# A change to a kernel

A Trainium2 kernel in raw Bass. Each change is traced through the code before it is run; then its result is given, and at the end why.

## The inputs

From the reference program:

~~~python
kernel_name = 'mk_xattn_ffn_d2_seqx_r4_843b65'
~~~

The reference program's inputs, by name, type and shape:

~~~text
x: float32 [2, 512, 256]
ctx_1024: float32 [2, 1024, 256]
fside_Bx16xSxS2_0: float32 [2, 16, 512, 1024]
fside_SxS2_0: float32 [512, 1024]
mask_1x1xSxS2_bk1: bool [1, 1, 512, 1024]
mask_BxS2_bf0: bool [2, 1024]
L0_xattn_Wq: float32 [256, 256]
L0_xattn_bq: float32 [256]
L0_xattn_Wk: float32 [256, 256]
L0_xattn_bk: float32 [256]
L0_xattn_Wv: float32 [256, 256]
L0_xattn_bv: float32 [256]
L0_xattn_Wo: float32 [256, 256]
L0_xattn_bo: float32 [256]
L0_ffn_router_w: float32 [256, 8]
L0_ffn_w0_kernel: float32 [8, 256, 1368]
L0_ffn_w1_kernel: float32 [8, 256, 1368]
L0_ffn_wo_kernel: float32 [8, 1368, 256]
L1_xattn_Wq: float32 [256, 256]
L1_xattn_bq: float32 [256]
L1_xattn_Wk: float32 [256, 256]
L1_xattn_bk: float32 [256]
L1_xattn_Wv: float32 [256, 256]
L1_xattn_bv: float32 [256]
L1_xattn_Wo: float32 [256, 256]
L1_xattn_bo: float32 [256]
L1_ffn_conf_w: float32 [8, 256]
L1_ffn_conf_b: float32 [8]
L1_ffn_gate_w: float32 [8, 1024, 256]
L1_ffn_up_w: float32 [8, 1024, 256]
L1_ffn_down_w: float32 [8, 256, 1024]
L1_ffn_wealth: float32 [8]
~~~

## The kernel

This version passes the check below. Parts that the changes do not touch are left out, as marked.

~~~python
from contextlib import ExitStack, contextmanager
import concourse.bass as bass
from concourse import mybir
F32 = mybir.dt.float32
BF16 = mybir.dt.bfloat16
U8 = mybir.dt.uint8
U32 = mybir.dt.uint32
I32 = mybir.dt.int32
ALU = mybir.AluOpType
ACT = mybir.ActivationFunctionType
AX = mybir.AxisListType
P = 128
B, SQ, SK, D = 2, 512, 1024, 256
NH, DH = 16, 16
TOK = B * SQ
NT = TOK // P
DT = D // P
QT = SQ // P
KT = SK // P
HG = 4
# ... lines 21 to 24 left out
NS = 4
# ... lines 26 to 39 left out
class Prog:
    def __init__(self, nc, t):
        self.nc, self.t, self.sems = nc, t, []
    def sem(self, name):
        s = self.nc.alloc_semaphore(name=name)
        self.sems.append(s)
        return s
# ... lines 47 to 55 left out
    def sb(self, ctx, name, shape, dt):
        return ctx.enter_context(self.nc.sbuf_tensor(name, shape, dt))
# ... lines 58 to 60 left out
        both = self.V[0][:].rearrange("p k h d -> p (k h d)").rearrange("p (i t n) -> p i t n", i=2, t=DT)
        return both[:, 0], both[:, 1]
    def late_parts(self):
        low = self.K[0][:].rearrange("p s h k -> p (s h k)").rearrange("p (i t n) -> p i t n", i=2, t=DT)[:, 0]
# ... lines 65 to 71 left out
    def banks(self, ctx, name, n):
        return ctx.enter_context(self.nc.psum_tensor(name, [P, n, 512], F32))
# ... lines 74 to 94 left out
        self.pr, self.l, self.m = pr, l, m
        self.junk = pr.sb(c, f"junk{tag}", [P, 2, 512], F32)
        self.ps = pr.banks(c, f"s_ps{tag}", 2)
# ... lines 98 to 122 left out
def row_plan(before):
    after = [(u, j) for u in range(1, NU) for j in range(32)]
    plan = {(-1, 0): after[:before]}
    at = before
    for u in range(NU):
        for kt in range(KT):
# ... lines 129 to 132 left out
            at = max(at, n)
# ... lines 134 to 136 left out
class RowRing:
    BANKS = 3
    def __init__(self, pr, c, l, m, first, plan):
        self.pr, self.l, self.m, self.first = pr, l, m, first
        self.junk = pr.sb(c, f"junk{l}", [P, self.BANKS, 512], F32)
        self.ps = pr.banks(c, f"s_ps{l}", self.BANKS)
# ... lines 143 to 199 left out
    def turn(self, pe, u, c2):
        pe.wait_ge(self.cut_done, (u - self.first) * 2 + c2 + 1)
        self.free(pe, "turn", u, c2)
        out = self.ps[:, self.bank("turn", u, c2)].bitcast(BF16)
        for q in range(2 * QT):
            mm = pe.transpose(out[STACK:ROWS, q * P:(q + 1) * P], self.m.mpart[:, c2, q], self.pr.ident_bf[:])
        mm.then_inc(self.turned, 1)
    def write(self, act, u, c2):
# ... lines 208 to 210 left out
        self.pr.nc.scalar.activation(rows.rearrange("p o h q -> p (o h q)"),
                                     self.ps[:, self.bank("turn", u, c2)].bitcast(BF16)[STACK:ROWS],
                                     ACT.Copy).then_inc(self.row_done, 1)
# ... lines 214 to 228 left out
class FirstMax:
    def __init__(self, pr, c, m):
        self.pr, self.m = pr, m
        self.ps = c.enter_context(pr.nc.psum_tensor("m_ps_first", [P, 1024], BF16))
# ... lines 233 to 240 left out
    def turn(self, pe, c2):
        pe.wait_ge(self.cut_done, c2 + 1)
        if c2:
            pe.wait_ge(self.row_done, 1)
        for q in range(2 * QT):
            mm = pe.transpose(self.ps[STACK:ROWS, q * P:(q + 1) * P], self.m.mpart[:, c2, q], self.pr.ident_bf[:])
        mm.then_inc(self.turned, 1)
    def write(self, act, c2):
        act.wait_ge(self.turned, c2 + 1)
        self.pr.nc.scalar.activation(self.pr.Q[0][STACK:ROWS, 0, 2 * c2:2 * c2 + 2].rearrange("p h q -> p (h q)"),
                                     self.ps[STACK:ROWS, :], ACT.Copy).then_inc(self.row_done, 1)
def opening(pr, m):
    nc, t = pr.nc, pr.t
    with pr.stage() as c:
        ctxT = pr.sb(c, "ctxT", [P, DT, B * SK], F32)
# ... lines 256 to 269 left out
        var, root, rstd = (pr.sb(c, f"an0_{x}", [P, NT], F32) for x in ("var", "root", "rstd"))
        kq_ps = pr.banks(c, "kq_ps", 3)
        v_ps = pr.banks(c, "v_ps", 2)
        row = RowPass(pr, c, 0, m, "_first")
# ... lines 274 to 276 left out
        ahead = RouterAhead(pr, c, 0, m, turned_w, row.ps[:, 0], top_f32[:, 64:72], top_f32)
# ... lines 278 to 284 left out
        s_rstd, s_y, s_tr, s_yT = (pr.sem(f"an0_{x}") for x in ("rstd_done", "y", "tr", "yT"))
        ready, hi_done, rest_done = pr.sem("kq_ready"), pr.sem("kq_hi_done"), pr.sem("kq_rest_done")
        full_done, drest_done = pr.sem("kq_full_done"), pr.sem("kq_drest_done")
# ... lines 288 to 293 left out
        NA = 8
# ... lines 295 to 306 left out
        with nc.Block() as block:
            @block.sync
            def _(sp):
                def tokens(i):
                    sp.dma_start(pr.x[:, i * NT // 2:(i + 1) * NT // 2],
# ... lines 312 to 318 stand in the diff
                sp.wait_ge(const_done, 2)
# ... lines 320 to 325 left out
                sp.dma_start(wv[:], t["wvT0"].rearrange("(t p) n -> p t n", p=P)).then_inc(wv_in, 16)
# ... lines 327 to 333 stand in the diff
                    sp.wait_ge(lo_done, n + 1)
# ... lines 335 to 342 left out
                sp.wait_ge(k_out[0][0], 48)
# ... lines 344 to 349 stand in the diff
                k_stack(pr, sp, 0, 0, 1)
# ... lines 351 to 366 left out
            def _(pool):
# ... lines 368 to 378 left out
                def low(n):
                    if n < NA:
# ... lines 381 to 391 stand in the diff
                       allow_small_or_imprecise_dtypes=True)
                for n in range(NA, NC):
                    pool.wait_ge(full_done, n - NA + 1)
                    pool.wait_ge(hi_done, n + 1)
                    pool.wait_ge(lo_done, n - 2)
                    g.tensor_tensor(rest[:, n % 3], full[:, n % 2], part(n, 0), ALU.subtract).then_inc(drest_done, 1)
                    if n > NA:
                        low(n - 1)
                    if n == NA + 2:
                        top.cut(pool, row, 0)
                low(NC - 1)
                pool.wait_ge(v_kept, NV // 2 - OWN)
                g.tensor_tensor(m.vals[:, OWN:NV // 2], m.vals[:, OWN:NV // 2],
# ... lines 405 to 412 stand in the diff
                    kind, dt, ch = cells[n]
                    w, src = (wk, ctxT) if kind == "k" else (wq, pr.yT)
                    for k in ks:
                        if k == 0:
# ... lines 417 to 422 left out
                            if 3 <= n < NA + 3:
                                pe.wait_ge(rest_done, n - 2)
                            elif n >= NA + 3:
                                pe.wait_ge(full_done, n - 2 - NA)
                                pe.wait_ge(hi_done, n - 2)
                        mm = pe.matmul(kq_ps[:, n % 3], w[:, k, dt * P:(dt + 1) * P],
# ... lines 429 to 431 left out
                def turn(half):
                    for j in range(2):
                        pe.wait_ge(s_y, 4 * half + 2 * j + 2)
                        if half:
                            pe.wait_ge(s_yT, j + 1)
                        for i in range(2):
                            for k in range(DT):
                                mm = pe.transpose(v_ps[:, j, (k * 2 + i) * P:(k * 2 + i + 1) * P],
                                                  pr.y[:, 4 * half + 2 * j + i, k * P:(k + 1) * P], pr.ident[:])
                        mm.then_inc(s_tr, 1)
                def value(n):
# ... lines 443 to 448 left out
                    for k in range(DT):
                        mm = pe.matmul(v_ps[:, n % 2, 0:D], ctxT[:, k, n * P:(n + 1) * P], wv[:, k],
# ... lines 451 to 453 left out
                for n in range(24):
                    pe.transpose(kq_ps[:, 2, 0:P], pr.ident[:], pr.ident[:])
                cell(0)
                turn(0)
                cell(1)
                cell(2)
                turn(1)
# ... lines 461 to 467 left out
                value(1)
# ... lines 469 to 475 stand in the diff
                pe.wait_ge(ahead.wn_done, 1)
                pe.wait_ge(pr.load[0][0], 16 * N_DMA)
                for r in range(NC - NA):
                    jobs = jobs_of(r)
                    row.scores(pe, jobs[:2])
                    cell(NA + r, (0,))
                    row.scores(pe, jobs[2:4])
                    cell(NA + r, (1,))
                    row.scores(pe, jobs[4:])
                    value(OWN + r)
                    if r == 1:
                        ahead.new_part(pe)
                for r in range(4):
# ... lines 489 to 493 left out
                    if r == 1:
# ... lines 495 to 506 stand in the diff
                act.dma_start(wk_raw, t["wkT0"].rearrange("(t p) n -> p t n", p=P)).then_inc(wk_in, 16)
                bias_in(act, bk, t["bk0"], wk_in)
                for i in range(4):
                    cols = slice(i * 512, (i + 1) * 512)
                    act.dma_start(ctxT[:, :, cols],
                                  t["ctxT"][:, cols].rearrange("(t p) n -> p t n", p=P)).then_inc(ctx_in[i], 16)
                def deviation(half):
                    act.wait_ge(s_var, half + 1)
                    h = slice(half * NT // 2, (half + 1) * NT // 2)
                    a.activation(root[:, h], var[:, h], ACT.Sqrt).then_inc(s_root, 1)
                def turned_out(j):
                    act.wait_ge(s_tr, j + 1)
                    a.activation(pr.yT[:, :, 2 * j * P:2 * (j + 1) * P],
                                 v_ps[:, j % 2].rearrange("p (k n) -> p k n", k=DT), ACT.Copy).then_inc(s_yT, 1)
                def high(n):
# ... lines 522 to 524 left out
                    a.activation(part(n, 0), kq_ps[:, n % 3], ACT.Identity, bias=bias(n)).then_inc(hi_done, 1)
                def whole(n):
                    if n >= NA + 2:
                        act.wait_ge(drest_done, n - NA - 1)
                    a.activation(full[:, n % 2], kq_ps[:, n % 3], ACT.Identity, bias=bias(n)).then_inc(full_done, 1)
                def middle(n):
                    if n < NA:
                        act.wait_ge(rest_done, n + 1)
                    else:
                        act.wait_ge(drest_done, n - NA + 1)
                    a.activation(part(n, 1), rest[:, n % 3], ACT.Copy).then_inc(mid_done, 1)
                act.wait_ge(wk_in, 48)
                a.activation(by_inner(wk[:]), by_head(wk_raw), ACT.Copy).then_inc(wk_done, 1)
# ... lines 538 to 559 left out
                ahead.keep_scalar(act)
                act.wait_ge(m_in, 32)
                a.activation(m.bias_hi[:], mcol[:].bitcast(U8), ACT.Copy, scale=-BIG)
                act.wait_ge(wq_done, 2)
                def value_kept(n):
                    act.wait_ge(v_ready, n + 1)
                    a.activation(m.vals[:, n], v_ps[:, n % 2, 0:D], ACT.Copy).then_inc(v_kept, 1)
                for n in range(NA, NC):
                    high(n)
                    whole(n)
                    if n > NA:
# ... lines 571 to 577 stand in the diff
                    if n == 2 * OWN + 4:
# ... lines 579 to 584 stand in the diff
                v = nc.vector
                def statistics(half):
                    h = slice(half * NT // 2, (half + 1) * NT // 2)
# ... lines 588 to 594 left out
                    v.tensor_scalar(var[:, h], mv[:, h, 1], EPS, None, ALU.add).then_inc(s_var, 1)
                def scale(half):
                    h = slice(half * NT // 2, (half + 1) * NT // 2)
                    dve.wait_ge(s_root, half + 1)
                    v.reciprocal(rstd[:, h], root[:, h]).then_inc(s_rstd, 1)
                    dve.wait_ge(s_rstd, 5 * half + 1)
                    v.tensor_tensor(root[:, h], rstd[:, h], rstd[:, h], ALU.mult).then_inc(s_rstd, 1)
                    dve.wait_ge(s_rstd, 5 * half + 2)
                    v.tensor_tensor(root[:, h], root[:, h], var[:, h], ALU.mult).then_inc(s_rstd, 1)
                    dve.wait_ge(s_rstd, 5 * half + 3)
                    v.tensor_scalar(root[:, h], root[:, h], -0.5, 1.5, ALU.mult, ALU.add).then_inc(s_rstd, 1)
                    dve.wait_ge(s_rstd, 5 * half + 4)
                    v.tensor_tensor(rstd[:, h], rstd[:, h], root[:, h], ALU.mult).then_inc(s_rstd, 1)
                def normalise(half):
                    dve.wait_ge(s_rstd, 5 * half + 5)
                    for i in range(half * NT // 2, (half + 1) * NT // 2):
                        v.tensor_scalar(pr.y[:, i], pr.x[:, i], mv[:, i, 0:1], rstd[:, i:i + 1],
                                        ALU.subtract, ALU.mult).then_inc(s_y, 1)
                def remainder(n):
                    dve.wait_ge(hi_done, n + 1)
# ... lines 615 to 632 left out
                for n in range(2, NA):
                    remainder(n)
                ahead.centre(dve)
# ... lines 636 to 643 left out
class RouterAhead:
    def __init__(self, pr, c, l, m, junk, turn_ps, sum_ps, out_ps):
        self.pr, self.l, self.m = pr, l, m
        self.wo_T, self.bo_T = junk[:, 0], junk[:, 1, 0:DT * P]
        self.turn_ps, self.sum_ps, self.out_ps = turn_ps, sum_ps, out_ps
        self.bo_col = pr.sb(c, f"bo_col{l}", [P, DT], F32)
# ... lines 650 to 656 stand in the diff
        t = self.pr.t
        eng.dma_start(self.pr.rw[:], t[("router", "confT")[self.l]].rearrange("(t p) e -> p t e", p=P)
                      ).then_inc(self.rw_in, 16)
    def load_output(self, eng):
        t = self.pr.t
        eng.dma_start(self.m.wo[:, :, 0:D], t[f"woT{self.l}"].rearrange("(t p) n -> p t n", p=P)).then_inc(self.wt_in, 16)
        for k in range(DT):
            eng.dma_start(self.bo_col[:, k:k + 1], t[f"bo{self.l}"][k * P:(k + 1) * P].unsqueeze(1)).then_inc(self.bc_in, 16)
    def total(self, pe):
        pe.wait_ge(self.rw_in, 16)
        for k in range(DT):
            mm = pe.matmul(self.sum_ps, self.pr.ones[:], self.pr.rw[:, k], start=(k == 0), stop=(k == DT - 1))
        mm.then_inc(self.sum_ready, 1)
    def turn(self, pe):
        pe.wait_ge(self.wt_in, 16)
        for k in range(DT):
            for n in range(DT):
# ... lines 674 to 686 stand in the diff
        for k in range(DT):
            for n in range(DT):
                pe.matmul(self.out_ps[:, 72 + 8 * k:80 + 8 * k], self.wo_T[:, (k * DT + n) * P:(k * DT + n + 1) * P],
                          pr.wc[:, n], start=(n == 0), stop=(n == DT - 1))
        pe.wait_ge(self.bn_done, DT)
# ... lines 692 to 698 stand in the diff
        self.pr.nc.vector.scalar_tensor_tensor(out=self.pr.wc[:], in0=self.sum_ps.unsqueeze(1).broadcast_to([P, DT, 8]),
                                               scalar=-1.0 / D, in1=self.pr.rw[:],
                                               op0=ALU.mult, op1=ALU.add).then_inc(self.wc_done, 1)
    def keep(self, dve):
        dve.wait_ge(self.wt_ready, 1)
        self.pr.nc.vector.tensor_copy(self.wo_T, self.turn_ps).then_inc(self.wn_done, 1)
    def keep_scalar(self, act):
        act.wait_ge(self.wt_ready, 1)
        self.pr.nc.scalar.activation(self.wo_T, self.turn_ps, ACT.Copy).then_inc(self.wn_done, 1)
    def spread(self, pool):
        pool.wait_ge(self.bc_in, 16 * DT)
# ... lines 710 to 726 stand in the diff
        g.tensor_tensor(xw[:], xw[:], self.out[:, 88:96].unsqueeze(1).broadcast_to([P, NT, 8]),
                        ALU.add).then_inc(self.fin, 1)
        pool.wait_ge(self.fin, 3)
class NormSteps:
    def __init__(self, pr, c, tag):
        self.pr, self.tag = pr, tag
        self.mv = pr.sb(c, f"{tag}_mv", [P, NT, 2], F32)
        self.rstd = pr.sb(c, f"{tag}_rstd", [P, NT], F32)
        self.var = pr.sb(c, f"{tag}_var", [P, NT], F32)
        self.root = pr.sb(c, f"{tag}_root", [P, NT], F32)
        self.s_var, self.s_root = pr.sem(f"{tag}_var_done"), pr.sem(f"{tag}_root_done")
        self.s_mv, self.s_rstd = (pr.sem(f"{tag}_{x}") for x in ("mv", "rstd"))
        self.s_y, self.s_tr, self.s_yT = (pr.sem(f"{tag}_{x}") for x in ("y", "tr", "yT"))
    def vector(self, dve):
        nc, pr = self.pr.nc, self.pr
# ... lines 742 to 746 left out
    def spread_of(self, dve, between):
        nc, pr = self.pr.nc, self.pr
# ... lines 749 to 751 left out
        nc.vector.tensor_scalar(self.var[:], self.mv[:, :, 1], EPS, None, ALU.add).then_inc(self.s_var, 1)
        between()
        self.scales(dve)
    def scales(self, dve):
        nc, pr = self.pr.nc, self.pr
        dve.wait_ge(self.s_var, 1)
        dve.wait_ge(self.s_root, 1)
        nc.vector.reciprocal(self.rstd[:], self.root[:]).then_inc(self.s_rstd, 1)
        dve.wait_ge(self.s_rstd, 1)
        nc.vector.tensor_tensor(self.root[:], self.rstd[:], self.rstd[:], ALU.mult).then_inc(self.s_rstd, 1)
        dve.wait_ge(self.s_rstd, 2)
        nc.vector.tensor_tensor(self.root[:], self.root[:], self.var[:], ALU.mult).then_inc(self.s_rstd, 1)
        dve.wait_ge(self.s_rstd, 3)
        nc.vector.tensor_scalar(self.root[:], self.root[:], -0.5, 1.5, ALU.mult, ALU.add).then_inc(self.s_rstd, 1)
        dve.wait_ge(self.s_rstd, 4)
        nc.vector.tensor_tensor(self.rstd[:], self.rstd[:], self.root[:], ALU.mult).then_inc(self.s_rstd, 1)
        dve.wait_ge(self.s_rstd, 5)
    def rows(self, i):
        nc, pr = self.pr.nc, self.pr
        nc.vector.tensor_scalar(pr.y[:, i], pr.x[:, i], self.mv[:, i, 0:1], self.rstd[:, i:i + 1],
                                ALU.subtract, ALU.mult).then_inc(self.s_y, 1)
    def root_of(self, act):
        act.wait_ge(self.s_var, 1)
        self.pr.nc.scalar.activation(self.root[:], self.var[:], ACT.Sqrt).then_inc(self.s_root, 1)
    def pool(self, pool):
        pool.wait_ge(self.s_mv, NT)
        self.pr.nc.gpsimd.tensor_scalar(self.var[:], self.mv[:, :, 1], EPS, None, ALU.add).then_inc(self.s_var, 1)
    def tensor(self, pe, ps, use=None):
# ... lines 780 to 792 left out
    def scalar(self, act, ps, between=None):
        act.wait_ge(self.s_var, 1)
        self.pr.nc.scalar.activation(self.root[:], self.var[:], ACT.Sqrt).then_inc(self.s_root, 1)
        if between:
            between()
        for j in range(NT // 2):
            act.wait_ge(self.s_tr, j + 1)
            self.pr.nc.scalar.activation(self.pr.yT[:, :, 2 * j * P:2 * (j + 1) * P],
                                         ps[:, j % 2].rearrange("p (k n) -> p k n", k=DT),
                                         ACT.Copy).then_inc(self.s_yT, 1)
# ... lines 803 to 806 left out
def bias_in(eng, dst, src, done):
    for i in range(2):
        at = slice(i * HG * DH, (i + 1) * HG * DH)
        eng.dma_start(dst[at], src[at].rearrange("(h d) t -> d h t", h=HG)).then_inc(done, 16)
# ... lines 811 to 824 left out
def keys_out(pr, eng, l, parts, done, i, b):
    dst = scratch(pr, "k_scr", l, i, b, SK)
    at = i % 2 * HG * DH
    for p in range(3):
        eng.dma_start(dst[:, p], parts[p][at:at + HG * DH, i // 2, b * SK:(b + 1) * SK]).then_inc(done, 16)
def queries_out(pr, sp, l, m, i, b):
    dst = scratch(pr, "q_scr", l, i, b, SQ)
    at = i % 2 * HG * DH
    for p in range(3):
        sp.dma_start(dst[:, p], m.q_parts[at:at + HG * DH, p, i // 2, b * SQ:(b + 1) * SQ]).then_inc(m.q_out[i][b], 16)
class Queries:
    CH = TOK // 512
    NQ = DT * CH
    def __init__(self, pr, c, m, prob, tps, qps):
        self.pr, self.m, self.tps, self.qps = pr, m, tps, qps
        self.norm = NormSteps(pr, c, "an1")
# ... lines 841 to 848 left out
        self.b4, self.ready, self.full_done, self.hi_done = (pr.sem(f"{x}1") for x in ("bq4_", "q_ready", "q_full_", "q_hi"))
# ... lines 850 to 854 left out
    def send(self, sp, i, b):
        n = i // 2 * self.CH + b
        sp.wait_ge(self.hi_done, n + 1)
# ... lines 858 to 868 stand in the diff
        sp.dma_start(m.bv[:], t["bv1"].partition_broadcast(P)).then_inc(m.ctx_in, 16)
        sp.wait_ge(self.s_pad, 1)
        for b in range(B):
            sp.dma_start(pr.K[b][PADROW:PADROW + 1].rearrange("p s h k -> p (s h) k"),
                         self.padbf[b:b + 1].unsqueeze(1).broadcast_to([1, 2 * HG, SK])).then_inc(m.pad_in, 16)
        for b in range(B):
            self.send(sp, 0, b)
            sp.wait_ge(m.q_out[0][b], 48)
            q_stack(pr, sp, 1, 0, b)
        for part in range(3):
            sp.dma_start(m.bias3[32 * part:32 * part + 32], t["mask_scr"][part]
                         .rearrange("(j r) k q -> r j (k q)", r=32)).then_inc(m.bias3_in, 16)
        for i in range(1, NG):
            for b in range(B):
                self.send(sp, i, b)
    def pool(self, pool):
        self.norm.pool(pool)
        pool.wait_ge(self.w_in, 48)
        self.pr.nc.gpsimd.tensor_copy(by_inner(self.wq), by_head(self.wq_raw)).then_inc(self.wq_done, 1)
# ... lines 888 to 894 stand in the diff
            for k in range(DT):
# ... lines 896 to 901 stand in the diff
            act.wait_ge(self.rest_done, n + 1)
            a.activation(self.part(n, 1), self.rest[:, n % 2], ACT.Copy).then_inc(self.mid_done, 1)
        def pad_rows():
            act.wait_ge(self.p_in, 16)
            a.activation(self.padbf, self.padin, ACT.Copy, scale=-BIG).then_inc(self.s_pad, 1)
        self.norm.scalar(act, self.tps, pad_rows)
        act.wait_ge(self.w_in, 48)
        a.activation(self.bq4[:], self.bq[:], ACT.Copy, scale=0.25).then_inc(self.b4, 1)
        act.wait_ge(self.b4, 1)
        for n in range(self.NQ):
# ... lines 912 to 915 left out
            a.activation(self.full[:, n % 2], self.qps[:, n], ACT.Identity, bias=self.bq4[:, dt:dt + 1],
                         scale=0.25).then_inc(self.full_done, 1)
            a.activation(self.part(n, 0), self.qps[:, n], ACT.Identity, bias=self.bq4[:, dt:dt + 1],
                         scale=0.25).then_inc(self.hi_done, 1)
# ... lines 920 to 922 left out
    def vector(self, dve, ahead):
        v = self.pr.nc.vector
        def low(n):
# ... lines 926 to 933 stand in the diff
            if n >= 2:
                dve.wait_ge(self.lo_done, n - 1)
            v.tensor_tensor(self.rest[:, n % 2], self.full[:, n % 2], self.part(n, 0),
# ... lines 937 to 942 stand in the diff
def attend(pr, l, m):
    nc, t = pr.nc, pr.t
    with pr.stage() as c:
# ... lines 946 to 949 left out
        row = RowRing(pr, c, l, m, 1 - l, plan)
        st_ps = pr.banks(c, f"st_ps{l}", 4)
        o_ps = pr.banks(c, f"o_ps{l}", 1)
# ... lines 953 to 955 left out
        evac_done, v_copied = (pr.sem(f"{x}{l}") for x in ("evac_done", "v_copied"))
# ... lines 957 to 963 stand in the diff
            cols_in, cut_step, cut_done, cut_out = (pr.sem(x) for x in ("cols_in", "cut_step", "cut_done", "cut_out"))
        with nc.Block() as block:
# ... lines 966 to 974 stand in the diff
                    if l == 1:
# ... lines 976 to 987 left out
                if l == 0:
                    sp.wait_ge(st_ready, (NU - 1) * 16)
                    sp.dma_start(pr.late_ctx(), t["ctxT"].rearrange("(t p) n -> p t n", p=P)).then_inc(pr.late_in, 16)
# ... lines 991 to 998 left out
            def _(pool):
# ... lines 1000 to 1025 left out
                if l == 1:
                    ask.pool(pool)
                    row.fill(pool)
                    ahead.spread(pool)
# ... lines 1030 to 1038 left out
                    values(0, 0, 0)
                    add_bias(2)
# ... lines 1041 to 1047 stand in the diff
                                            ALU.add).then_inc(v_sum, 1)
                    pool.wait_ge(v_sum, 1)
# ... lines 1050 to 1067 left out
            def _(pe):
# ... lines 1069 to 1077 left out
                def head_bias(kt, h):
                    if l == 0:
                        mm = pe.matmul(st_ps[:, h], pr.ident_bf[:], m.bias_hi[:, kt], start=False, stop=True)
                    else:
                        for j in range(4):
                            mm = pe.matmul(st_ps[32 * j:32 * j + 32, h], pr.ident3[:], m.bias3[:, j, kt],
# ... lines 1084 to 1086 left out
                def weigh(u, kt):
# ... lines 1088 to 1091 left out
                    for h in range(HG):
                        mm = pe.matmul(o_ps[32 * h:32 * h + 32, 0], V[u % B][:, kt, h], prob[:, kt % 2, h],
                                       start=(kt == 0), stop=(kt == KT - 1))
                    mm.then_inc(pv_done, 1)
                def value(n):
                    if n >= 4:
                        pe.wait_ge(v_read, n - 3)
                    else:
                        pe.wait_ge(ask.hi_done, n + 1)
                    for k in range(DT):
                        mm = pe.matmul(st_ps[:, n % 4, 0:D], m.ctx[:, k, n * P:(n + 1) * P], m.wv[:, k],
                                       start=(k == 0), stop=(k == DT - 1))
                    mm.then_inc(v_ready, 1)
                def stay_warm(n):
# ... lines 1106 to 1120 stand in the diff
                    pe.sem_inc(row.ready, 32 + len(plan[-1, 0]))
                    pe.wait_ge(load[1], 16 * N_DMA)
                else:
                    pe.wait_ge(m.pad_in, 16 * B)
                    pe.wait_ge(m.ctx_in, 48)
                    for n in range(B * KT):
                        row.scores(pe, [(0, 2 * n), (0, 2 * n + 1)])
# ... lines 1128 to 1134 stand in the diff
                    pe.wait_ge(m.bias3_in, 48)
                    pe.wait_ge(v_read, B * KT)
                def step(u, kt):
# ... lines 1138 to 1163 left out
                    if u + 1 < NU and kt in TURN_AT:
                        row.turn(pe, u + 1, TURN_AT.index(kt))
# ... lines 1166 to 1173 left out
            def _(act):
                act.sem_inc(exp_done, 2)
                act.sem_inc(evac_done, 2)
# ... lines 1177 to 1183 stand in the diff
                        if n == 13:
                            row.write(act, 0, 0)
                    row.write(act, 0, 1)
                    act.wait_ge(ask.lo_done, ask.NQ)
                def evacuate(u):
                    i, b = divmod(u, B)
                    act.wait_ge(pv_done, u * 8 + KT + 2)
                    nc.scalar.activation(m.out[:, i, b], o_ps[:, 0], ACT.Copy).then_inc(evac_done, 1)
                for u in range(NU):
                    for kt in range(KT):
                        for hp in range(2):
# ... lines 1195 to 1197 left out
                            nc.scalar.activation(prob[:, kt % 2, 2 * hp:2 * hp + 2], st_ps[:, 2 * hp:2 * hp + 2],
# ... lines 1199 to 1205 left out
            def _(dve):
# ... lines 1207 to 1215 left out
def project(pr, c, l, m):
# ... lines 1217 to 1221 left out
    o_ps = pr.banks(c, f"o_tok_ps{l}", 3)
# ... lines 1223 to 1227 left out
    with nc.Block() as block:
        @block.tensor
        def _(pe):
# ... lines 1231 to 1262 left out
        def _(act):
            def logit_part(i):
                act.wait_ge(y_ready, i + 1)
                act.wait_ge(x_done, i + 1)
                nc.scalar.activation(pr.lw[:, i], y_ps[:, i % 2, D:D + 8], ACT.Copy).then_inc(lw_done, 1)
            for i in range(NT):
                act.wait_ge(t_ready, i + 1)
                nc.scalar.activation(oT[:, i % 2], t_ps[:, i % 2, 0:D].rearrange("p (k n) -> p k n", k=DT),
                                     ACT.Copy).then_inc(t_done, 1)
# ... lines 1272 to 1276 left out
        def _(dve):
# ... lines 1278 to 1337 left out
def moe_capacity(pr):
# ... lines 1339 to 1342 left out
    with pr.stage() as c:
# ... lines 1344 to 1359 left out
        norm = NormSteps(pr, c, "fn0")
# ... lines 1361 to 1364 left out
        top, low = pr.sb(c, "gate_top", [P, NT], F32), pr.sb(c, "gate_low", [P, NT], F32)
# ... lines 1366 to 1379 left out
        k_ready, full_done = pr.sem("late_ready"), pr.sem("late_full")
# ... lines 1381 to 1387 left out
        with nc.Block() as block:
            @block.sync
            def _(sp):
# ... lines 1391 to 1417 left out
            def _(pool):
# ... lines 1419 to 1439 left out
            def _(pe):
# ... lines 1441 to 1474 left out
                for g in range(NT):
# ... lines 1476 to 1479 left out
                    else:
                        pe.wait_ge(full_done, 3 + g)
# ... lines 1482 to 1492 left out
                for g in range(NT):
                    r, at = divmod(g, 4)
# ... lines 1495 to 1497 left out
                pe.wait_ge(full_done, NK)
# ... lines 1499 to 1534 left out
            def _(act):
                def key_out(n):
# ... lines 1537 to 1539 left out
                    nc.scalar.activation(pr.late_full(n), kps[:, n % 3], ACT.Identity, bias=bias).then_inc(full_done, 1)
# ... lines 1541 to 1545 left out
                for g in range(NT):
                    act.wait_ge(d_ready, g + 1)
                    nc.scalar.activation(ein[:, :, :, g * CAP:(g + 1) * CAP],
                                         dps(g).rearrange("p (k e c) -> p k e c", k=DT, e=E0),
                                         ACT.Copy).then_inc(d_done, 1)
# ... lines 1551 to 1562 left out
            def _(dve):
# ... lines 1564 to 1572 left out
                def best(src, one_hot, done):
# ... lines 1574 to 1577 left out
                    v.tensor_tensor(one_hot, order, over_e(low[:]), ALU.is_equal).then_inc(done, 1)
# ... lines 1579 to 1646 left out
def moe_top2(pr):
    nc, t = pr.nc, pr.t
    with pr.stage() as c:
        wg = pr.sb(c, "wg", [P, NS, DT, I1], F32)
        wu = pr.sb(c, "wu", [P, NS, DT, I1], F32)
        wd = pr.sb(c, "wd", [P, NS, I1 // P, D], F32)
# ... lines 1653 to 1656 left out
        x_saved, share_done, share_out = pr.sem("x_saved"), pr.sem("share_done"), pr.sem("share_out")
        shares = t["e_scr"].rearrange("e r m -> (e r m)")[0:2 * TOK]
        table = pr.sb(c, "expert_table", [P, TILES], I32)
# ... lines 1660 to 1667 stand in the diff
        cb = pr.sb(c, "conf_b", [P, E1], F32)
        wealth = pr.sb(c, "wealth", [P, E1], F32)
# ... lines 1670 to 1678 left out
        both = lambda name: pr.sb(c, name, [P, 2, NT, E1], F32)
        one, pick = both("one_hot"), both("pick")
        top, low = [g2("bid0"), g2("bid1")], g2("bid_low")
        k2 = lambda name: pr.sb(c, name, [P, 2, NT], F32)
        full, slot_f, spot = (k2(x) for x in ("full_steps", "slot_f", "spot_in"))
        parts, start, end = g1("parts"), g1("start"), g1("end")
# ... lines 1685 to 1722 left out
        with nc.Block() as block:
            @block.sync
# ... lines 1725 to 1734 stand in the diff
                for T in range(1, TILES):
# ... lines 1736 to 1746 stand in the diff
                g = nc.gpsimd
# ... lines 1748 to 1783 left out
                def deliver(T):
                    if T == 0:
                        pool.wait_ge(x_saved, 16)
# ... lines 1787 to 1804 left out
            def _(pe):
                def stay_warm(n):
                    for _ in range(n):
                        pe.transpose(xt_ps[:, 0, 0:P], pr.ident[:], pr.ident[:])
# ... lines 1809 to 1850 left out
                def begin(T):
                    pe.wait_ge(w_in[T % NS], T // NS * 48 + 48)
# ... lines 1853 to 1871 left out
            def _(act):
# ... lines 1873 to 1876 left out
                for g in range(NT):
                    nc.scalar.activation(pr.y[:, g], pr.x[:, g], ACT.Identity, bias=nmr[:, g:g + 1],
                                         scale=norm.rstd[:, g:g + 1]).then_inc(norm.s_y, 1)
                act.wait_ge(norm.s_y, NT)
# ... lines 1881 to 1883 left out
                nc.scalar.activation(hot_token[:, :, 1], hot_step[:], ACT.Copy, scale=low_t[:, 0:1]).then_inc(tok_done, 1)
# ... lines 1885 to 1889 left out
                nc.scalar.activation(low[:], low[:], ACT.Exp).then_inc(exp_done, 1)
# ... lines 1891 to 1895 left out
            def _(dve):
# ... lines 1897 to 2002 left out
        pr = Prog(nc, t)
        pr.x = pr.sb(ctx, "x_tok", [P, NT, D], F32)
        pr.y = pr.sb(ctx, "y_tok", [P, NT, D], F32)
        pr.stats = pr.sb(ctx, "x_stats", [P, NT, 6], F32)
        pr.yT = pr.sb(ctx, "y_T", [P, DT, TOK], F32)
        pr.ident = pr.sb(ctx, "ident", [P, P], F32)
        pr.ident_bf = pr.sb(ctx, "ident_bf", [P, P], BF16)
        pr.ident3 = pr.sb(ctx, "ident3", [3 * 32, 32], BF16)
        pr.rw = pr.sb(ctx, "router", [P, DT, 8], F32)
        pr.wc = pr.sb(ctx, "router_centred", [P, DT, 8], F32)
        pr.xw = pr.sb(ctx, "logits_old", [P, NT, 8], F32)
        pr.lw = pr.sb(ctx, "logits_add", [P, NT, 8], F32)
        pr.late_bk = pr.sb(ctx, "late_bk", [P, DT], F32)
        pr.late_in, pr.late_out = pr.sem("late_in"), pr.sem("late_out")
        pr.load = [[pr.sem(f"kq_in{l}{b}") for b in range(B)] for l in range(2)]
        pr.lower = pr.sb(ctx, "lower", [P, P], F32)
        pr.ones = pr.sb(ctx, "ones", [P, P], F32)
        pr.desc = pr.sb(ctx, "desc", [P, 8], F32)
        pr.place = pr.sb(ctx, "place", [P, CAP], F32)
# ... lines 2022 to 2032 left out
    T = lambda x: np.ascontiguousarray(np.swapaxes(x, -1, -2))
# ... lines 2034 to 2078 left out
~~~

## The check

Each version is built for the chip and then run in the instruction-level simulator with its race detector on. The run must end, and the outputs must be finite and agree with the reference within bounds. A version can fail by a data race, a semaphore race, a deadlock, NaN or inf, wrong values, a read of memory that it has not written, or a refusal by the build. The simulator fills memory that was never written with NaN and refuses most reads of bytes that still belong to an earlier tile.

## Change 1, to the kernel above

~~~diff
--- before.py
+++ after.py
@@ -312,7 +312,6 @@
                                  t["x"].rearrange("(t p) d -> p t d", p=P)[:, i * NT // 2:(i + 1) * NT // 2]
                                  ).then_inc(x_in[i], 16)
                 tokens(0)
-                ahead.load_router(sp)
                 sp.dma_start(wq_raw, t["wqT0"].rearrange("(t p) n -> p t n", p=P)).then_inc(wq_in, 16)
                 bias_in(sp, bq, t["bq0"], wq_in)
                 tokens(1)
@@ -327,7 +326,7 @@
                 sp.dma_start(m.bv[:], t["bv0"].partition_broadcast(P)).then_inc(wv_in, 16)
                 sp.dma_start(mrow[:], t["mask"].rearrange("(t p) k -> p t k", p=P)).then_inc(m_in, 16)
                 sp.dma_start(mcol[:], t["maskT"].rearrange("(t p) k -> p t k", p=P)).then_inc(m_in, 16)
-                ahead.load_output(sp)
+                ahead.load_router(sp)
                 def split_done(n):
                     sp.wait_ge(hi_done, n + 1)
                     sp.wait_ge(mid_done, n + 1)
@@ -344,6 +343,7 @@
                 k_stack(pr, sp, 0, 0, 0)
                 sp.wait_ge(m.q_out[0][0], 48)
                 q_stack(pr, sp, 0, 0, 0)
+                ahead.load_output(sp)
                 k_out_of(0, 1, 4)
                 q_out_of(0, 1, 5)
                 sp.wait_ge(k_out[0][1], 48)
@@ -381,11 +381,11 @@
                         pool.wait_ge(rest_done, n + 1)
                     pool.wait_ge(mid_done, n + 1)
                     g.tensor_tensor(part(n, 2), rest[:, n % 3], part(n, 1), ALU.subtract).then_inc(lo_done, 1)
-                for n in range(2):
+                for n in range(NA):
                     low(n)
                 ahead.spread(pool)
-                for n in range(2, NA):
-                    low(n)
+                pool.wait_ge(s_rstd, 10)
+                ahead.deviation(pool, var, rstd)
                 g.iota(pr.desc[:], pattern=[[-1, 8]], base=8, channel_multiplier=0,
                        allow_small_or_imprecise_dtypes=True)
                 g.iota(pr.place[:], pattern=[[1, CAP]], base=0, channel_multiplier=0,
@@ -405,8 +405,7 @@
                                 m.bv[:].unsqueeze(1).broadcast_to([P, NV // 2 - OWN, D]), ALU.add).then_inc(v_sum, 1)
                 top.cut(pool, row, 1)
                 pool.wait_ge(v_sum, 1)
-                pool.wait_ge(s_rstd, 10)
-                ahead.finish(pool, var, rstd)
+                ahead.finish(pool, 2)
             @block.tensor
             def _(pe):
                 def cell(n, ks=range(DT)):
@@ -469,7 +468,7 @@
                 pe.wait_ge(id_zero, 3)
                 ahead.total(pe)
                 ahead.turn(pe)
-                ahead.old_part(pe)
+                ahead.old_part(pe, range(0, 4), ahead.out_ps)
                 value(2)
                 value(3)
                 pe.wait_ge(const_in, 16 * 2 * B)
@@ -495,12 +494,14 @@
                         top.turn(pe, 0)
                 pe.wait_ge(pr.load[0][1], 16 * N_DMA)
                 row.scores(pe, NEXT[:3])
+                pe.wait_ge(hi_done, NA + 2)
+                pe.wait_ge(full_done, 2)
+                ahead.old_part(pe, range(4, 8), kq_ps[:, 0])
                 top.turn(pe, 1)
                 row.scores(pe, NEXT[3:])
-                pe.wait_ge(hi_done, NA + 2)
-                pe.wait_ge(full_done, 2)
-                for n in range(4):
-                    pe.matmul(kq_ps[:, 0, 0:D], pr.ident[:], ctxT[:, 0, 0:D], start=True, stop=True)
+                pe.wait_ge(full_done, 3)
+                for n in range(2):
+                    pe.matmul(kq_ps[:, 1, 0:D], pr.ident[:], ctxT[:, 0, 0:D], start=True, stop=True)
             @block.scalar
             def _(act):
                 a = nc.scalar
@@ -571,7 +572,8 @@
                         middle(n - 1)
                     value_kept(OWN + n - NA)
                     if n == NA + 2:
-                        ahead.store(act)
+                        ahead.store_old(act, range(0, 4), ahead.out_ps, 1)
+                        ahead.store_new(act)
                 middle(NC - 1)
                 for n in range(2 * OWN, NV):
                     value_kept(n)
@@ -579,6 +581,7 @@
                         top.write(act, 0)
                 act.wait_ge(s_rstd, 10)
                 a.activation(root[:], var[:], ACT.Exp)
+                ahead.store_old(act, range(4, 8), kq_ps[:, 0], 2)
                 top.write(act, 1)
             @block.vector
             def _(dve):
@@ -650,7 +653,8 @@
         self.out = pr.sb(c, f"ahead{l}", [P, 96], F32)
         self.std = pr.sb(c, f"std_old{l}", [P, NT], F32)
         self.rw_in, self.wt_in, self.bc_in = (pr.sem(f"{x}{l}") for x in ("rw_in", "wt_in", "bc_in"))
-        self.sum_ready, self.wt_ready, self.out_ready = (pr.sem(f"{x}{l}") for x in ("rsum_", "wt_ready", "ahead_ready"))
+        self.sum_ready, self.wt_ready = pr.sem(f"rsum_{l}"), pr.sem(f"wt_ready{l}")
+        self.old_ready, self.new_ready = pr.sem(f"ahead_old{l}"), pr.sem(f"ahead_new{l}")
         self.wc_done, self.wn_done, self.bn_done = (pr.sem(f"{x}{l}") for x in ("wc_done", "wn_done", "bn_done"))
         self.out_done, self.fin = pr.sem(f"ahead_out{l}"), pr.sem(f"ahead_fin{l}")
     def load_router(self, eng):
@@ -674,13 +678,14 @@
                 mm = pe.transpose(self.turn_ps[:, (k * DT + n) * P:(k * DT + n + 1) * P],
                                   self.m.wo[:, k, n * P:(n + 1) * P], self.pr.ident[:])
         mm.then_inc(self.wt_ready, 1)
-    def old_part(self, pe):
+    def old_part(self, pe, tiles, ps):
         pr = self.pr
         pe.wait_ge(self.wc_done, 1)
-        for g in range(NT):
+        for g in tiles:
             for k in range(DT):
-                pe.matmul(self.out_ps[:, g * 8:(g + 1) * 8], pr.yT[:, k, g * P:(g + 1) * P], pr.wc[:, k],
-                          start=(k == 0), stop=(k == DT - 1))
+                mm = pe.matmul(ps[:, g * 8:(g + 1) * 8], pr.yT[:, k, g * P:(g + 1) * P], pr.wc[:, k],
+                               start=(k == 0), stop=(k == DT - 1))
+        mm.then_inc(self.old_ready, 1)
     def new_part(self, pe):
         pr = self.pr
         pe.wait_ge(self.wn_done, 1)
@@ -692,7 +697,7 @@
         for n in range(DT):
             mm = pe.matmul(self.out_ps[:, 88:96], self.bo_T[:, n * P:(n + 1) * P], pr.wc[:, n],
                            start=(n == 0), stop=(n == DT - 1))
-        mm.then_inc(self.out_ready, 1)
+        mm.then_inc(self.new_ready, 1)
     def centre(self, dve):
         dve.wait_ge(self.rw_in, 16)
         dve.wait_ge(self.sum_ready, 1)
@@ -710,17 +715,22 @@
         for n in range(DT):
             self.pr.nc.gpsimd.tensor_scalar(self.bo_T[:, n * P:(n + 1) * P], self.pr.ones[:], self.bo_col[:, n:n + 1],
                                             None, ALU.mult).then_inc(self.bn_done, 1)
-    def store(self, act):
-        act.wait_ge(self.out_ready, 1)
+    def store_old(self, act, tiles, ps, n):
+        act.wait_ge(self.old_ready, n)
+        at = slice(tiles[0] * 8, (tiles[-1] + 1) * 8)
+        self.pr.nc.scalar.activation(self.out[:, at], ps[:, at], ACT.Copy).then_inc(self.out_done, 1)
+    def store_new(self, act):
+        act.wait_ge(self.new_ready, 1)
         a = self.pr.nc.scalar
-        a.activation(self.out[:], self.out_ps[:, 0:96], ACT.Copy).then_inc(self.out_done, 1)
+        a.activation(self.out[:, 88:96], self.out_ps[:, 88:96], ACT.Copy).then_inc(self.out_done, 1)
         a.activation(self.m.wo[:, :, D:D + 8], self.out_ps[:, 72:88].rearrange("p (k e) -> p k e", k=DT),
                      ACT.Copy).then_inc(self.out_done, 1)
-    def finish(self, pool, var, rstd):
+    def deviation(self, pool, var, rstd):
+        self.pr.nc.gpsimd.tensor_tensor(self.std[:], var[:], rstd[:], ALU.mult).then_inc(self.fin, 1)
+        pool.wait_ge(self.fin, 1)
+    def finish(self, pool, parts):
         g, xw = self.pr.nc.gpsimd, self.pr.xw
-        pool.wait_ge(self.out_done, 2)
-        g.tensor_tensor(self.std[:], var[:], rstd[:], ALU.mult).then_inc(self.fin, 1)
-        pool.wait_ge(self.fin, 1)
+        pool.wait_ge(self.out_done, 2 + parts)
         g.tensor_tensor(xw[:], self.out[:, 0:NT * 8].rearrange("p (g e) -> p g e", g=NT),
                         self.std[:].unsqueeze(2).broadcast_to([P, NT, 8]), ALU.mult).then_inc(self.fin, 1)
         pool.wait_ge(self.fin, 2)
@@ -858,11 +868,13 @@
         sp.wait_ge(self.mid_done, n + 1)
         sp.wait_ge(self.lo_done, n + 1)
         queries_out(self.pr, sp, 1, self.m, i, b)
-    def sync(self, sp):
+    def sync(self, sp, ahead):
         pr, m, t = self.pr, self.m, self.pr.t
         sp.dma_start(self.wq_raw, t["wqT1"].rearrange("(t p) n -> p t n", p=P)).then_inc(self.w_in, 16)
         bias_in(sp, self.bq, t["bq1"], self.w_in)
         sp.dma_start(self.padin.bitcast(U32), t["pad"]).then_inc(self.p_in, 16)
+        ahead.load_router(sp)
+        ahead.load_output(sp)
         sp.dma_start(m.bias_rows[:], t["amask"].rearrange("(t p) k -> p t k", p=P)).then_inc(m.rows_in, 16)
         sp.dma_start(m.ctx, t["ctxT"].rearrange("(t p) n -> p t n", p=P)).then_inc(m.ctx_in, 16)
         sp.dma_start(m.wv[:], t["wvT1"].rearrange("(t p) n -> p t n", p=P)).then_inc(m.ctx_in, 16)
@@ -888,7 +900,6 @@
     def tensor(self, pe, ahead):
         self.norm.tensor(pe, self.tps)
         pe.wait_ge(self.wq_done, 1)
-        pe.wait_ge(ahead.wc_done, 1)
         for n in range(self.NQ):
             dt, ch = divmod(n, self.CH)
             pe.wait_ge(self.norm.s_yT, NT // 4 * (ch + 1))
@@ -896,6 +907,9 @@
                 mm = pe.matmul(self.qps[:, n], self.wq[:, k, dt * P:(dt + 1) * P],
                                self.pr.yT[:, k, ch * 512:(ch + 1) * 512], start=(k == 0), stop=(k == DT - 1))
             mm.then_inc(self.ready, 1)
+            if n == 1:
+                ahead.total(pe)
+                ahead.turn(pe)
     def scalar(self, act):
         a = self.pr.nc.scalar
         def middle(n):
@@ -926,8 +940,6 @@
             dve.wait_ge(self.mid_done, n + 1)
             v.tensor_tensor(self.part(n, 2), self.rest[:, n % 2], self.part(n, 1), ALU.subtract).then_inc(self.lo_done, 1)
         self.norm.vector(dve)
-        ahead.centre(dve)
-        ahead.keep(dve)
         for n in range(self.NQ):
             dve.wait_ge(self.full_done, n + 1)
             dve.wait_ge(self.hi_done, n + 1)
@@ -937,6 +949,9 @@
                             ALU.subtract).then_inc(self.rest_done, 1)
             if n >= 1:
                 low(n - 1)
+            if n == 1:
+                ahead.centre(dve)
+                ahead.keep(dve)
         low(self.NQ - 1)
 class Mem:
     pass
@@ -957,7 +972,7 @@
         v_ready, v_read, v_sum = (pr.sem(f"{x}{l}") for x in ("v1_ready", "v1_read", "v1_sum"))
         if l == 1:
             ask = Queries(pr, c, m, prob, row.ps, st_ps)
-            ahead = RouterAhead(pr, c, 1, m, row.junk, row.ps[:, 2], st_ps[:, 3, 0:8], o_ps[:, 0])
+            ahead = RouterAhead(pr, c, 1, m, row.junk, row.ps[:, 2], o_ps[:, 0, 64:72], o_ps[:, 0])
         if l == 0:
             cols = pr.sb(c, "mask1_cols", [P, KT, SQ], F32)
             cparts = pr.sb(c, "mask1_parts", [P, 3, KT, SQ], BF16)
@@ -966,9 +981,7 @@
             @block.sync
             def _(sp):
                 if l == 1:
-                    ahead.load_router(sp)
-                    ahead.load_output(sp)
-                    ask.sync(sp)
+                    ask.sync(sp, ahead)
                 sp.dma_start(m.bo[:], t[f"bo{l}"].partition_broadcast(P)).then_inc(m.wo_in, 16)
                 def stacks(i, b):
                     sp.wait_ge(load[b], i * (16 * N_DMA))
@@ -1041,7 +1054,8 @@
                     row.cut(pool, 0, 0, 1)
                     add_bias(3)
                     pool.wait_ge(ask.norm.s_rstd, 5)
-                    ahead.finish(pool, ask.norm.var, ask.norm.rstd)
+                    ahead.deviation(pool, ask.norm.var, ask.norm.rstd)
+                    ahead.finish(pool, 1)
                 else:
                     values(0, 0, 0)
                     nc.gpsimd.tensor_tensor(m.vals[:, KT:], m.vals[:, KT:], m.bv[:].unsqueeze(1).broadcast_to([P, KT, D]),
@@ -1106,15 +1120,12 @@
                     for _ in range(n):
                         pe.matmul(o_ps[:, 0, 0:D], pr.ident[:], pr.yT[:, 0, 0:D], start=True, stop=True)
                 if l == 1:
-                    stay_warm(4)
-                    ahead.total(pe)
-                    ahead.turn(pe)
-                    stay_warm(2)
+                    stay_warm(8)
                     ask.tensor(pe, ahead)
-                    ahead.old_part(pe)
+                    ahead.old_part(pe, range(NT), ahead.out_ps)
                     ahead.new_part(pe)
                     pe.wait_ge(ask.norm.s_yT, NT // 2)
-                    for _ in range(6):
+                    for _ in range(3):
                         pe.matmul(row.ps[:, 2, 0:D], pr.ident[:], pr.yT[:, 0, 0:D], start=True, stop=True)
                 pe.wait_ge(load[0], 16 * N_DMA)
                 if l == 0:
@@ -1128,7 +1139,7 @@
                         value(n)
                         if n == 12:
                             row.turn(pe, 0, 0)
-                    pe.wait_ge(ahead.out_done, 2)
+                    pe.wait_ge(ahead.out_done, 3)
                     stay_warm(4)
                     row.turn(pe, 0, 1)
                     pe.wait_ge(load[1], 16 * N_DMA)
@@ -1177,7 +1188,8 @@
                 if l == 1:
                     ask.scalar(act)
                     nc.scalar.activation(m.warm[:], pr.desc[:], ACT.Exp)
-                    ahead.store(act)
+                    ahead.store_old(act, range(NT), ahead.out_ps, 1)
+                    ahead.store_new(act)
                     for n in range(B * KT):
                         act.wait_ge(v_ready, n + 1)
                         nc.scalar.activation(m.vals[:, n], st_ps[:, n % 4, 0:D], ACT.Copy).then_inc(v_read, 1)
@@ -1660,8 +1672,9 @@
         w_in = [pr.sem(f"w1_in{s}") for s in range(NS)]
         def load_gate(sp, e, s):
             sp.dma_start(wg[:, s], t["gateT"][e].rearrange("(t p) i -> p t i", p=P)).then_inc(w_in[s], 16)
-        def load_others(sp, e, s):
+        def load_up(sp, e, s):
             sp.dma_start(wu[:, s], t["upT"][e].rearrange("(t p) i -> p t i", p=P)).then_inc(w_in[s], 16)
+        def load_down(sp, e, s):
             sp.dma_start(wd[:, s], t["downT"][e].rearrange("(t p) d -> p t d", p=P)).then_inc(w_in[s], 16)
         norm = NormSteps(pr, c, "fn1")
         nmr = pr.sb(c, "minus_mean", [P, NT], F32)
@@ -1725,10 +1738,10 @@
             def _(sp):
                 sp.dma_start(cb[:], t["conf_b"].partition_broadcast(P)).then_inc(c_in, 16)
                 sp.dma_start(wealth[:], t["wealth"].partition_broadcast(P)).then_inc(c_in, 16)
+                load_gate(sp, 0, 0)
+                load_up(sp, 0, 0)
                 sp.wait_ge(y_out, 16)
-                load_gate(sp, 0, 0)
-                load_others(sp, 0, 0)
-                sp.dma_start(t["out"].rearrange("(t p) d -> p t d", p=P), pr.x[:]).then_inc(x_saved, 16)
+                load_down(sp, 0, 0)
                 sp.wait_ge(share_done, 1)
                 sp.dma_start(shares.rearrange("(t p k) -> p t k", p=P, k=2), share[:]).then_inc(share_out, 16)
                 sp.wait_ge(table_done, 1)
@@ -1736,11 +1749,14 @@
                     e = sp.value_load(table[0:1, T:T + 1], min_val=0, max_val=E1 - 1)
                     if T >= NS:
                         sp.wait_ge(y_ready, T - NS + 1)
-                    load_gate(sp, e, T % NS)
                     if T == 1:
                         for s in range(2):
                             sp.wait_ge(xg_in[s], 16)
-                    load_others(sp, e, T % NS)
+                    load_gate(sp, e, T % NS)
+                    load_up(sp, e, T % NS)
+                    load_down(sp, e, T % NS)
+                    if T == 1:
+                        sp.dma_start(t["out"].rearrange("(t p) d -> p t d", p=P), pr.x[:]).then_inc(x_saved, 16)
                 all_sent(sp)
             @block.gpsimd
             def _(pool):
~~~

### Trace

1. The hunks, in diff order.
 - Opening, sync: `load_router` goes after the masks, `load_output` after the first `q_stack`. These feed `rw_in`, `wt_in`, `bc_in`.
 - Opening, pool: all eight `low(n)` precede `spread`. `deviation` is new, and `finish(pool, 2)` follows.
 - Opening, tensor: old tiles 0-3 go to `ahead.out_ps`, tiles 4-7 to `kq_ps[:, 0]`. Warm matmuls go to `kq_ps[:, 1]`.
 - Opening, scalar: `store_old` twice, `store_new` once.
 - `RouterAhead`: `out_ready` becomes `old_ready` and `new_ready`. `out_done` counts one per old part plus 2.
 - Queries: loads move into `sync`; total and turn go after cell 1; centre and keep after DVE trip 1.
 - `attend`: `sum_ps` moves to `o_ps[:, 0, 64:72]`, the warm counts change, the `out_done` wait becomes 3, and the store is split.
 - `moe_top2`: gate and up loads go before `y_out`, and the out save goes after tile 1's loads.

2. Opening loads. Can `pe.wait_ge(self.wt_in, 16)` close a cycle with SP, which now waits for `k_out[0][0]` and `m.q_out[0][0]` first? Those wait for hi, mid and lo of early cells. The next calls name cells 4 and 5, so earlier ones are involved. Pool now runs `low(0)` to `low(7)` with no wait on `bc_in` in between, so `spread` no longer holds them back. The split results do not need the output weights. The issue order of cells 3 to 7 is in lines 461 to 467, left out. The printed lines show no cycle.

3. Is `bc_in` reached? `spread` waits for 32, two DMAs of 16, both in `load_output`. `centre` waits for `rw_in`, loaded before the split outputs. Both close.

4. `kq_ps[:, 0]` for tiles 4-7. NC is 8 key cells plus 4 query cells, 12. Bank 0 holds cells 0, 3, 6, 9. PE waits `hi_done` 10 and `full_done` 2, the increments of cells 8 and 9, so cell 9's readers have finished. The writes cover columns 32:64. `store_old(..., 2)` waits for `old_ready` 2 and reads `at` = 32:64. The later warm matmuls use bank 1, so they do not meet this read.

5. Bank 1 now waits only `full_done` 3. Cell 10 is read by `high(10)` and then `whole(10)`. The Trainium skill gives ScalarE a strict FIFO queue, and the third full increment belongs to the later read. Closed.

6. Opening, the first split store, on the bank of `top_f32`. Does ACT read columns 0:32 while `new_part` writes 72:96? ACT runs `value_kept(OWN + 2)` first, waiting `v_ready` OWN+3. PE issues `new_part` at r=1, before `value(OWN + 2)` at r=2. The TensorE page says matmuls complete in program order, so `new_part` has finished. The old-ready wait alone would not give that; the value wait does.

7. `top.turn(pe, 0)` later overwrites this bank. Its own waits name only `cut_done`. Any further wait on the stores would be in lines 489 to 493, left out; no finding rests on it.

8. Counts. Opening: store_old 1, store_new 2, store_old 1, total 4; `finish(pool, 2)` waits 4. Layer 1: 1 + 2 = 3; `finish(pool, 1)` and PE wait 3. `fin`: deviation gives 1, the multiply 2, the add 3. All agree. `std` reads var and rstd after `s_rstd` 10 or 5. Output columns 0:32, 32:64 and 88:96 are all written before `finish`; 64:88 is not read by it.

9. Layer 1, `sum_ps` in `o_ps`. `total` writes 64:72, DVE `centre` reads it. The next PE write into that bank is `old_part`, behind `wc_done` 1. Cells 2 and 3 write `qps`, which is `st_ps`. The turn writes `row.ps[:, 2]`, and the transposed tokens use banks 0 and 1 (`ps[:, j % 2]`). `keep` is awaited through `wn_done` before bank 2 is rewritten. DVE trip 1 needs only cells 0 and 1, issued before `total`, so there is no cycle.

10. Layer 1, the split store. PE runs `ahead.old_part(pe, range(NT), ahead.out_ps)`, whose last matmul gives `old_ready` 1, and then at once `ahead.new_part(pe)`. That waits `wn_done` and `bn_done`, given by DVE and pool, and writes `out_ps` columns 72:96. ACT runs `ask.scalar`, the warm Exp, and `store_old`, which waits only `old_ready` 1 and reads `ps[:, 0:64]`. Both are `o_ps[:, 0]`: columns 0:64 and 72:96 in fp32 lie in one 2 KiB bank, on all 128 partitions.

11. Does something else order the two? The last ACT work before the store waits `rest_done` 4. DVE gives that after `keep`, which proves the transpose was copied, not that PE finished `new_part`. PE gives no signal between `old_ready` and `new_ready`, and `new_ready` is awaited only by `store_new`, after the read. In the other direction, `new_part` waits for nothing from ACT after its store. `bn_done` depends on pool and the `bo_col` DMAs, so the last two matmuls may come arbitrarily late. The removed `store` waited `out_ready`, given after every `new_part` matmul; that order is gone. The opening's value wait from step 6 has no counterpart here.

12. Do disjoint columns save it? The PSUM page says a TensorE write and a ScalarE read of one bank and quadrant collide even at disjoint columns, and that the guard must be by bank. In ordinary timing PE may well finish during the last query copies, so the overlap need not occur in one run; the lack of order remains.

13. `moe_top2`. Three loads of 16 each still give 48 per slot. The save to `out` now waits for `xg_in[0]` and `xg_in[1]`; `deliver(0)` waits for `x_saved`. Whether pool gathers tile 1 before `deliver(0)` is in lines left out. Gate and up write this stage's own `wg` and `wu`; no printed line gives them an earlier reader.

14. Weighing. The counts and opening banks hold. The one fault shown is ACT's `store_old` against PE's `new_part` in `o_ps[:, 0]` of layer 1, unordered on one bank. It is possible rather than certain as a timed overlap, but no printed wait orders it. The forecast is a race report of the bank-conflict kind.

Verdict before the run: it fails with a data race (chance of passing: 36 in 100).

### Result

The version failed with a data race.

~~~text
PsumBankConflict: PSUM bank conflict (core 0): Activation READ(o_ps1) and the earlier PE WRITE(o_ps1) both use PSUM bank 7, partitions 0-31, and nothing orders them: the earlier instruction is PE instruction #2013 and engine Activation is only synchronized with PE instructions through #2007.
Prior Instruction I-5593 :  PE Matmult out=[dt.float32@o_ps1_set+88:[[512, 128], [1, 8]]] in=[dt.float32@router_centred_set+8:[[16, 128], [1, 8]], dt.float32@junk1_set+640:[[1536, 128], [1, 128]]] start_tensor_calc=False stop_tensor_calc=True tile_size=(128, 128) tile_position=(0, 0)  update:S[ahead_new1]++1
Current Instruction I-8136 : ACT Activation wait:S[ahead_old1]>=1 out=[dt.float32@ahead1_set:[[96, 128], [1, 64]]] in=[dt.float32@o_ps1_set:[[512, 128], [1, 64]], 0, 1, 0] func=ActivationFunctionType.Copy  update:S[ahead_out1]++1
~~~

## Trying a fix

Steps 10 to 12 found it. I-5593, PE #2013, is the last `new_part` matmul, at offset 88; I-8136 is `store_old`, waiting `ahead_old1` 1 and synchronized only through #2007. The repair must put `new_ready` before this read. The opening's first store already has its value wait.

~~~diff
--- before.py
+++ after.py
@@ -1189,6 +1189,6 @@
                     ask.scalar(act)
                     nc.scalar.activation(m.warm[:], pr.desc[:], ACT.Exp)
+                    ahead.store_new(act)
                     ahead.store_old(act, range(NT), ahead.out_ps, 1)
-                    ahead.store_new(act)
                     for n in range(B * KT):
                         act.wait_ge(v_ready, n + 1)
~~~

`store_new` waits `new_ready` 1, given after every matmul of both parts, so all three reads of the bank follow PE's writes. `out_done` still reaches 3 before `finish` and the next PE write there. The removed `store` waited at the same place, so no new cycle appears. The remaining risk is a second fault hidden by this one, in `moe_top2`, where the save to `out` rests on left-out gather order. Chance of passing: 85 in 100.

The patched version passed the check.

The run confirms that taking `new_ready` before ACT's first read of the bank cures the fault; the patched version was not run on a chip. In layer 1 the wait on `old_ready` now adds nothing, and the early copy of the old part is given up. "The repair must put `new_ready` before this read" is too strong: making PE wait for that copy before `new_part` would also order the pair. The opening was left as it is, and the passing run reported nothing there; the lines left out of it were not traced.

## Why change 1 failed

The rule is on the Trainium skill's PSUM page: a TensorE write and a ScalarE read of one bank and quadrant must be ordered, whatever the columns. Before the change, the single wait on `out_ready`, given by the last matmul of `new_part`, protected both reads. A chip would be harmed when the accesses overlap: that page reports `PSUM_COLLISION` and wrong read data even at disjoint columns. Whether this kernel's timing makes them overlap was not run.

The trace in hindsight. The forecast was right. Steps 10 and 11 decided it and hold, and step 12 applied the bank rule to disjoint columns. Steps 2, 7 and 13 stopped at left-out lines; step 6 used printed waits, `value_kept(OWN + n - NA)` at n = NA + 2 against `value(OWN + r)` at r = 2. The failing result by itself settles the layer 1 pair. The patched version keeps the opening's load order and its order of stores, the `kq_ps[:, 0]` use and the expert load order, and these drew no report in the simulator; for a chip they stay not run.

To carry over. When one completion semaphore over several matmul groups is split, check for each reader on another engine that it is also ordered against the later groups written to the same bank and quadrant, even at disjoint columns.
